# A change to a kernel

A Trainium2 kernel in Tile. Each change is traced through the code before it is run; then its result is given, and at the end why.

## The inputs

From the reference program:

~~~python
kernel_name = 'mk_recurrent_d1_jaxref_r2_63b9a3'
_drawn_inputs = setup_inputs
def setup_inputs(seed: int=0):
    np.random.seed(seed)
    _w = jnp.asarray
    def _L0_attn_setup():
        import jax, jax.numpy as jnp
        import numpy as np
        import math
        B, L, D, N = (8, 2048, 512, 16)
        key = jax.random.key(seed)
        k1, k2, k3, k4, k5, k6 = jax.random.split(key, 6)
        return {'x': jax.random.normal(k1, (B, L, D), dtype=jnp.float32), 'delta': jax.random.normal(k2, (D, N, 1), dtype=jnp.float32), 'alpha': jax.random.normal(k3, (D, N, 1), dtype=jnp.float32), 'beta': jax.random.normal(k4, (D, N, 1), dtype=jnp.float32), 'gamma': jax.random.normal(k5, (D, N), dtype=jnp.float32), 'omega': jax.random.normal(k6, (D,), dtype=jnp.float32)}
    _L0_attn_in = _L0_attn_setup()
    def _L0_ffn_setup():
        import jax, jax.numpy as jnp
        import numpy as np
        D_MODEL = 512
        NUM_EXPERTS = 8
        TOP_K = 2
        key = jax.random.key(seed)
        ks = jax.random.split(key, 5)
        scale = 1.0 / np.sqrt(D_MODEL)
        x = jax.random.normal(ks[0], (4, 1024, D_MODEL), dtype=jnp.float32)
        We = jax.random.uniform(ks[1], (NUM_EXPERTS, D_MODEL, D_MODEL), jnp.float32, -scale, scale)
        be = jax.random.uniform(ks[2], (NUM_EXPERTS, D_MODEL), jnp.float32, -scale, scale)
        Wg = jax.random.uniform(ks[3], (NUM_EXPERTS, D_MODEL), jnp.float32, -scale, scale)
        bg = jax.random.uniform(ks[4], (NUM_EXPERTS,), jnp.float32, -scale, scale)
        return {'x': x, 'We': We, 'be': be, 'Wg': Wg, 'bg': bg}
    _L0_ffn_in = _L0_ffn_setup()
    _d = {'L0_attn_x': _L0_attn_in['x'], 'L0_attn_delta': _L0_attn_in['delta'], 'L0_attn_alpha': _L0_attn_in['alpha'], 'L0_attn_beta': _L0_attn_in['beta'], 'L0_attn_gamma': _L0_attn_in['gamma'], 'L0_attn_omega': _L0_attn_in['omega'], 'L0_ffn_We': _L0_ffn_in['We'], 'L0_ffn_be': _L0_ffn_in['be'], 'L0_ffn_Wg': _L0_ffn_in['Wg'], 'L0_ffn_bg': _L0_ffn_in['bg']}
    _x0 = _d['L0_attn_x']
    _d['L0_attn_x'] = jax.random.normal(jax.random.fold_in(jax.random.key(seed), 1), (2, 4096, 512), dtype=_x0.dtype)
    del _x0
    return _d
def setup_inputs(seed=0):
    import zlib
    import numpy as np
    out = dict(_drawn_inputs(seed))
    spreads = {}
    factors = {'L0_ffn_be': 4.592}
    for name, (base, spread) in spreads.items():
        noise = np.random.default_rng([zlib.crc32(name.encode()), seed]).standard_normal(out[name].shape)
        drawn = base * np.exp(spread * noise) if base else spread * noise
        out[name] = jnp.asarray(drawn.astype(out[name].dtype))
    for name, factor in factors.items():
        out[name] = (out[name] * factor).astype(out[name].dtype)
    return out
~~~

## The kernel

This version passes the check below. Parts that the changes do not touch are left out, as marked.

~~~python
from contextlib import ExitStack
import concourse.bass as bass
import concourse.tile as tile
from concourse import mybir
from concourse.masks import make_identity
from concourse._compat import with_exitstack
FP = mybir.dt.float32
BF = mybir.dt.bfloat16
U32 = mybir.dt.uint32
I32 = mybir.dt.int32
AF = mybir.ActivationFunctionType
ALU = mybir.AluOpType
AX = mybir.AxisListType
P = 128
EPS = 1e-5
SX = 4
DOUBLED = 2
TO_ACT = (0, 2)
IL = 2
AHEAD = 7
READY = 5
TURNED = 3
BEHIND = 2
EARLY = 2
NOWHERE = float(1 << 20)
class InOrder:
    def __init__(self, tc):
        self.tc = tc
        self.last = {}
        self.info = mybir.DependencyInfo(
            mybir.DependencyClass.NoSync, mybir.DependencyReason.SCHED_ONLY
        )
        for name in ("tensor", "vector", "scalar", "gpsimd", "sync"):
            setattr(self, name, InOrderEngine(self, getattr(tc.nc, name)))
    def follow(self, made):
        before = self.last.get(made.ins.engine)
        if before is not None:
            self.tc.add_manual_dep(made.ins, before.name, self.info, reason="in order")
        self.last[made.ins.engine] = made.ins
        return made
class InOrderEngine:
    def __init__(self, order, engine):
        self.order = order
        self.engine = engine
    def __getattr__(self, name):
        make = getattr(self.engine, name)
        return lambda *args, **kwargs: self.order.follow(make(*args, **kwargs))
@with_exitstack
def tile_ssm_then_moe(
    ctx: ExitStack,
    tc: tile.TileContext,
    x: bass.AP,
# ... lines 53 to 61 left out
):
    nc = tc.nc
    C, _, D = x_rev.shape
    T = C * P
    NE = w_e.shape[0]
    KD = D // P
    N = params.shape[2] * P // D
    GD = P // N
    G = D // GD
    CB = C // n_batch
    NT = C + NE - 1
    QD = D // 4
    GQ = QD // GD
    NR = 4
    NP = GD // NR
    NS = 4
    TB = 6
    H = P // 2
    NB2 = n_batch // 2
    PSUM = bass.MemoryType.PSUM
    const = ctx.enter_context(tc.tile_pool(name="const", bufs=1))
    dram = ctx.enter_context(tc.tile_pool(name="dram", bufs=1, space=bass.MemoryType.DRAM))
    k_dram = dram.tile([D // IL, 2 * H * IL], FP)
    s_dram = dram.tile([T, D + SX], FP)
    yx_dram = dram.tile([T, 2 * D], FP)
    ident = const.tile([P, P], FP)
    x_idx = [const.tile([P, NT], U32, name=f"x_idx{r}") for r in range(2)]
    o_idx = [const.tile([P, NT], U32, name=f"o_idx{r}") for r in range(2)]
    e_idx = [const.tile([P, NT], I32, name=f"e_idx{r}") for r in range(2)]
    eps = const.tile([P, 1], FP)
    io = InOrder(tc)
    make_identity(io, ident)
    sm = const.tile([P, 6, 12], FP)
    io.gpsimd.memset(eps, EPS)
    big = const.tile([P, 5, QD * C], FP)
    def bc(ap, *shape):
        return ap.to_broadcast(list(shape))
    w_sb = big[:, 1:3, :].rearrange("p i (e k d) -> p (i e) k d", k=KD, d=D)
    be_sb = big[:, 4, 0 : NE * D].rearrange("p (e d) -> p e d", d=D)
    spare = {4: NE * D, 3: 0, 0: 0}
    def buffers(n, region, width):
        at = spare[region]
        spare[region] = at + n * width
        assert spare[region] <= QD * C
        return [big[:, region, at + i * width : at + (i + 1) * width] for i in range(n)]
    FIRST = AHEAD + 1
    xn_b = buffers(2, 4, D)
    xnT_b = buffers(2, 4, D)
    yx_b = buffers(2, 4, 2 * D) + buffers(5, 3, 2 * D)
    sg_b = buffers(4, 3, D + SX)
    y_b = buffers(4, 0, D)
    g_b = buffers(3, 0, D)
    o_b = buffers(4, 0, D)
    x_b = buffers(5, 0, D)
    def gather(to, of, idx):
        io.gpsimd.indirect_dma_start(
            out=to, out_offset=None, in_=of,
            in_offset=bass.IndirectOffsetOnAxis(ap=idx, axis=0),
        )
    puts = []
    def scatter(to, r, j, of):
        put = io.gpsimd.indirect_dma_start(
            out=to, out_offset=bass.IndirectOffsetOnAxis(ap=o_idx[r][:, j : j + 1], axis=0),
            in_=of, in_offset=None, bounds_check=T - 1, oob_is_err=False,
        )
        for before in puts:
            tc.declare_no_dep(
                put.ins, before.ins, reason="each token has one slot: other rows"
            )
        puts.append(put)
    held_e = {}
    def experts_of(r, j, engine):
        n = 4
        key = (r, j // n, engine)
        if key not in held_e:
            j0 = j // n * n
            j1 = min(j0 + n, NT)
            _, held_e[key] = nc.values_load_multi_w_load_instructions(
                e_idx[r][0:1, j0:j1], engines=[engine], min_val=0, max_val=NE - 1,
                skip_runtime_bounds_check_because="a count of NE - 1 comparisons",
            )
        return held_e[key][j % n]
    work_list = [(r, j) for r in range(2) for j in range(NT)]
    def x_of(i):
        r, j = work_list[i]
        if r == 1 and j < FIRST:
            return x_b[j]
        return yx_b[i % len(yx_b)][:, D : 2 * D]
    def fetch(i):
        r, j = work_list[i]
        if r == 0 or j < FIRST:
            gather(x_of(i), x, x_idx[r][:, j : j + 1])
        if r == 1:
            gather(sg_b[j % len(sg_b)], s_dram[:, :], x_idx[r][:, j : j + 1])
    def fetch_first(i):
        r, j = work_list[i]
        gather(yx_b[i % len(yx_b)], yx_dram[:, :], x_idx[r][:, j : j + 1])
    def mean_of(i):
        m = sm[:, i % 6, :]
        io.vector.bn_stats(m[:, 0:6], x_of(i))
        io.vector.bn_aggr(m[:, 6:8], m[:, 0:6])
        io.scalar.activation(m[:, 8:9], m[:, 7:8], AF.Sqrt, bias=eps)
    def normalise(i):
        r, j = work_list[i]
        if r == 0:
            m = sm[:, i % 6, :]
            io.vector.reciprocal(m[:, 8:9], m[:, 8:9])
            mean, rstd = m[:, 6:7], m[:, 8:9]
        else:
            sg = sg_b[j % len(sg_b)]
            shift, rstd = sg[:, D + 2 : D + 3], sg[:, D + 3 : D + 4]
            io.vector.tensor_scalar(
                xn_b[i % len(xn_b)], x_of(i), rstd, shift, ALU.mult, ALU.add
            )
            return
        io.vector.tensor_scalar(
            xn_b[i % len(xn_b)], x_of(i), mean, rstd, ALU.subtract, ALU.mult
        )
    def turn(i, pt):
        xn = xn_b[i % len(xn_b)]
        for k in range(KD):
            io.tensor.transpose(pt[:, k, :], xn[:, k * P : (k + 1) * P], ident)
        io.scalar.copy(xnT_b[i % len(xnT_b)], pt.rearrange("p k t -> p (k t)"))
    def expert(i, pe):
        r, j = work_list[i]
        e = experts_of(r, j, mybir.EngineType.PE)
        xnT = xnT_b[i % len(xnT_b)]
        for k in range(KD):
            io.tensor.matmul(
                pe, xnT[:, k * P : (k + 1) * P],
                w_sb[:, bass.ds(e, 1), k, :].rearrange("p e d -> p (e d)"),
                start=k == 0, stop=k == KD - 1,
            )
    def bias_of(i):
        r, j = work_list[i]
        e = experts_of(r, j, mybir.EngineType.DVE)
        return be_sb[:, bass.ds(e, 1), :].rearrange("p e d -> p (e d)")
    def weights_of(i):
        sg = sg_b[work_list[i][1] % len(sg_b)]
        return sg[:, D : D + 1], sg[:, D + 1 : D + 2]
    def end_first(i, pe):
        r, j = work_list[i]
        yx = yx_b[i % len(yx_b)]
        io.vector.tensor_add(yx[:, 0:D], pe, bias_of(i))
        scatter(yx_dram[:, :], r, j, yx)
    def take_first(i):
        w1, w2 = weights_of(i)
        io.scalar.activation(
            y_b[i % len(y_b)], yx_b[i % len(yx_b)][:, 0:D], AF.Copy, scale=w1
        )
    def add_bias(i):
        w1, w2 = weights_of(i)
        y = y_b[i % len(y_b)]
        io.vector.scalar_tensor_tensor(y, bias_of(i), w2, y, ALU.mult, ALU.add)
    def add_expert(i, pe):
        w1, w2 = weights_of(i)
        y = y_b[i % len(y_b)]
        io.vector.scalar_tensor_tensor(y, pe, w2, y, ALU.mult, ALU.add)
        io.scalar.activation(g_b[i % len(g_b)], y, AF.Silu)
    def put_out(i):
        r, j = work_list[i]
        g, o = g_b[i % len(g_b)], o_b[i % len(o_b)]
        io.vector.tensor_mul(g, g, sg_b[j % len(sg_b)][:, 0:D])
        io.vector.tensor_add(o, g, yx_b[i % len(yx_b)][:, D : 2 * D])
        scatter(out, r, j, o)
    with ExitStack() as ab:
        abc = ab.enter_context(tc.tile_pool(name="ab_const", bufs=1))
        xn = big[:, 0:4, :].rearrange("p i (d c) -> p (i d) c", c=C)
        xs = [big[:, i, :].rearrange("p (d c) -> p d c", c=C) for i in range(4)]
        steps = abc.tile([P, P + 1], FP)
        assert 2 * CB == C and NP * n_batch <= NE
        mask = abc.tile([P, NE, C], BF)
        carry = mask[:, 0 : NP * n_batch]
        lnq = abc.tile([P, G], FP)
        q_half = abc.tile([P, G], FP)
        coef_p = abc.tile([P, G, NP], FP)
        stats = abc.tile([P, C, 4], FP)
        gate_b = abc.tile([P, NE], FP)
        flip = abc.tile([P, P], FP)
        logits = abc.tile([P, C, NE], FP)
        toep_b = abc.tile([P, TB, GD, H], FP)
        came_b = abc.tile([P, NS * NP * 2 * C], FP)
        came = came_b.rearrange("p (i d s c) -> p i d s c", i=NS, d=NP, s=2)
        work = ab.enter_context(tc.tile_pool(name="ab_work", bufs=2))
        ps_w = ab.enter_context(tc.tile_pool(name="ps_w", bufs=1, space=PSUM))
        ps_y = ab.enter_context(tc.tile_pool(name="ps_y", bufs=NR + 2, space=PSUM))
        ps_r = ab.enter_context(tc.tile_pool(name="ps_r", bufs=1, space=PSUM))
        iota_e = abc.tile([P, NE], FP)
        iota_s = abc.tile([P, P], BF)
        token = abc.tile([P, C, 2], BF)
        iota_f = abc.tile([P, NT], FP)
        tri = abc.tile([P, P], BF)
        ones = abc.tile([P, P], BF)
        def toep_of(g, half):
            return toep_b[half * H : (half + 1) * H, g % TB].rearrange("p h t -> p (h t)")
        def load_toep(g):
            src = k_dram[g * GD // IL : (g + 1) * GD // IL, 0:H]
            io.sync.dma_start(
                out=toep_of(g, g % 2).rearrange("p (h t) -> p h t", h=GD // IL),
                in_=bass.AP(
                    src.tensor, src.offset, [[IL, H], [2 * H * IL, GD // IL], [1, H * IL]]
                ),
            )
            return toep_b[:, g % TB].rearrange("p h t -> p (h t)").rearrange(
                "p (h t i) -> p h i t", i=IL, t=H
            )
        def double_toep(g):
            copy = io.scalar.copy if g % NS in TO_ACT else io.gpsimd.tensor_copy
            copy(toep_of(g, 1 - g % 2), toep_of(g, g % 2))
        def powers_of(u):
            powers = work.tile([P, NS, P + 1], FP, tag="powers")
            for i in range(NS):
                g = u * NS + i
                io.scalar.activation(powers[:, i, :], steps, AF.Exp, scale=lnq[:, g : g + 1])
            return powers
        def decay_of(u, n):
            g = u * NS + 2 * n
            decay = work.tile([P, 2, NP * 2 * C], FP, tag="decay")
            for i in range(2):
                io.scalar.activation(
                    decay[:, i, :], carry.rearrange("p s c -> p (s c)"), AF.Copy,
                    scale=q_half[:, g + i : g + i + 1],
                )
            return decay
        def turn_powers(u, powers):
            pw = ps_w.tile([P, NS, P], FP, tag="hw", name="pw")
            for i in range(NS):
                io.tensor.transpose(pw[:, i, :], powers[:, i, 0:P], ident)
            w = work.tile([P, NS, P], FP, tag="w", bufs=1)
            io.scalar.copy(w, pw)
            return w
        def by_seq(ap):
            return ap.rearrange("p i d (b c) -> p (i d) b c", b=NB2)
        def states(u, w):
            gs = slice(u * NS, (u + 1) * NS)
            for s in range(2):
                half = slice(s * H, (s + 1) * H)
                ph = ps_y.tile([P, NS, NP, C], FP, tag="py", name="ph")
# ... lines 300 to 314 left out
        def scan(n, decay):
            two = came[:, 2 * n : 2 * n + 2].rearrange("p i d s c -> p (i d s c)")
            io.vector.tensor_tensor_scan(
                two, decay.rearrange("p i k -> p (i k)"), two, 0.0, ALU.mult, ALU.add
            )
        def banks():
            return [ps_y.tile([P, NS, NP, C], FP, tag="py", name=f"py{r}") for r in range(NR)]
        def from_states(u, pys, powers):
            for i in range(NS):
                for s in range(2):
                    for r in range(NR):
                        rows = slice(32 * r, 32 * r + 32)
                        io.tensor.matmul(
                            pys[r][s * H : (s + 1) * H, i], powers[rows, i, H + 1 : P + 1],
                            came[rows, i, :, s], start=False, stop=False,
                        )
        def from_chunks(u, i, pys, toep):
            g = u * NS + i
            for r in range(NR):
                for d in range(NP):
                    ch = r * NP + d
                    for s in range(2):
                        half = slice(s * H, (s + 1) * H)
                        io.tensor.matmul(
                            pys[r][half, i, d, :], toep[half, ch // IL, ch % IL],
                            xs[g // GQ][half, g % GQ * GD + ch, :],
                            start=i == 0 and d == 0, stop=i == NS - 1 and d == NP - 1,
                        )
        def outputs_end(u, sq, pys):
            to = sq.rearrange("p c (s i r d) -> p s r i d c", i=NS, r=NR, d=NP)
            for r in range(NR):
                copy = io.vector.tensor_copy if r == 1 else io.scalar.copy
                copy(to[:, u * NS % GQ // NS, r], pys[r])
        with ExitStack() as ph0:
            su = ph0.enter_context(tc.tile_pool(name="setup", bufs=1))
            xtp = ph0.enter_context(tc.tile_pool(name="xnT", bufs=2))
            LC = 4
            NQ = C // LC
            NX = 4
# ... lines 354 to 357 left out
            def load(q):
                io.sync.dma_start(
                    out=xt_b[q % NX], in_=x_rev[q * LC : (q + 1) * LC].rearrange("c p d -> p c d")
                )
            par = su.tile([P, 4, G], FP)
            om = su.tile([P, KD], FP)
            wg_sb = su.tile([P, KD, 32], FP)
# ... lines 365 to 377 left out
            own = su.tile([P, GD], FP)
# ... lines 379 to 392 left out
            pa = su.tile([P, 2, G], FP)
            q = su.tile([P, G], FP)
            coef = su.tile([P, G], FP)
# ... lines 396 to 399 left out
            def stats_of(q):
                st = xtp.tile([P, LC, 6], FP, tag="st")
                for i in range(LC):
                    io.vector.bn_stats(st[:, i, :], xt_b[q % NX][:, i, :])
                    io.vector.bn_aggr(stats[:, q * LC + i, 2:4], st[:, i, :])
            KT = D // IL // P
            NB = 4 * IL
# ... lines 407 to 437 left out
            k_ps = ps_r.tile([P, KT, IL, H], FP, tag="rt", name="k_ps")
# ... lines 439 to 456 left out
            own_p = su.tile([P, NP], FP)
# ... lines 458 to 463 left out
            def kernel_out():
                io.vector.tensor_copy(kp[:, :, :, H - 1 : 2 * H - 1], k_ps)
                io.vector.tensor_add(
                    kp[:, :, :, H - 1], kp[:, :, :, H - 1],
                    om.rearrange("p (k i) -> p k i", i=IL),
                )
                io.sync.dma_start(
                    out=k_dram.rearrange("(k p) m -> p k m", p=P),
                    in_=kp_flat.rearrange("p (k m) -> p k m", k=KT),
                )
            def root(q):
                rstd = stats[:, q * LC : (q + 1) * LC, 3]
                io.scalar.activation(rstd, rstd, AF.Sqrt, bias=eps)
            def rest(q):
                mean, rstd = (stats[:, q * LC : (q + 1) * LC, i] for i in (2, 3))
                io.vector.reciprocal(rstd, rstd)
                io.vector.scalar_tensor_tensor(mean, mean, -1.0, rstd, ALU.mult, ALU.mult)
            def apply(q, i, engine):
                c = q * LC + i
                shift, rstd = stats[:, c, 2:3], stats[:, c, 3:4]
                to, of = xn[:, :, c], xt_b[q % NX][:, i, :]
                if engine is io.scalar:
                    engine.activation(to, of, AF.Identity, bias=shift, scale=rstd)
                else:
                    engine.tensor_scalar(to, of, rstd, shift, ALU.mult, ALU.add)
            def turn_chunk(q, i):
                pt = ps_y.tile([P, KD, P], FP, tag="py", name="pt")
                for k in range(KD):
                    io.tensor.transpose(
                        pt[:, k, :], xn[:, k * P : (k + 1) * P, q * LC + i], ident
                    )
                io.scalar.copy(xt_b[q % NX][:, i, :], pt.rearrange("p k t -> p (k t)"))
            lqs_of = {}
            def gate(q):
                xnT = xt_b[q % NX].rearrange("p c (k t) -> p c k t", k=KD)
                lq = ps_y.tile([P, P], FP, tag="py", name="lq")
                for k in range(KD):
                    for i in range(LC):
                        io.tensor.matmul(
                            lq[32 * i : 32 * i + 32, :], wg_sb[:, k, :], xnT[:, i, k, :],
                            start=k == 0, stop=k == KD - 1,
                        )
                lqs_of[q] = xtp.tile([P, P], FP, tag="lqs", name="lqs")
                io.vector.tensor_copy(lqs_of[q], lq)
            def gate_end(q):
                lt = ps_y.tile([P, LC, 32], FP, tag="py", name="lt")
                io.tensor.transpose(lt.rearrange("p c j -> p (c j)"), lqs_of.pop(q), ident)
                io.vector.tensor_add(
                    logits[:, q * LC : (q + 1) * LC, :], lt[:, :, 0:NE],
                    bc(gate_b.unsqueeze(1), P, LC, NE),
                )
# ... lines 515 to 517 left out
            for q in range(NQ):
# ... lines 519 to 549 left out
                if q == 7:
# ... lines 551 to 560 left out
                    later = token[H:P, :, 1]
                    io.gpsimd.tensor_scalar(later, later, float(H), None, ALU.add)
                if q == 9:
                    io.gpsimd.memset(flip, 0.0)
                    for s in range(2):
                        io.gpsimd.affine_select(
                            out=flip, in_=flip, compare_op=ALU.not_equal, fill=1.0,
                            base=1 - H - s * P, pattern=[[1, P]], channel_multiplier=1,
                        )
                    io.vector.memset(ones, 1.0)
                    io.gpsimd.memset(tri, 1.0)
                    io.gpsimd.affine_select(
                        out=tri, in_=tri, compare_op=ALU.is_gt, fill=0.0,
                        base=0, pattern=[[1, P]], channel_multiplier=-1,
                    )
            for i in range(LC):
                turn_chunk(NQ - 1, i)
            for g in range(DOUBLED):
                double_toep(g)
            states(0, w.pop(0))
            for n in range(2):
                scan(n, decay.pop((0, n)))
                decay[1, n] = decay_of(1, n)
            w[1] = turn_powers(1, powers[1])
            pys0 = banks()
            from_chunks(0, 0, pys0, toeps.pop(0))
            toeps[TB - 1] = load_toep(TB - 1)
            double_toep(DOUBLED)
            gate_end(NQ - 2)
            gate(NQ - 1)
            from_chunks(0, 1, pys0, toeps.pop(1))
            toeps[TB] = load_toep(TB)
            double_toep(DOUBLED + 1)
            gate_end(NQ - 1)
        rt = ab.enter_context(tc.tile_pool(name="route", bufs=1))
        def rtile(name, shape=None, dt=FP):
            return rt.tile(shape or [P, C, NE], dt, name=name)
        lo, hi = rtile("lo", [P, 2, C], BF), rtile("hi", [P, 2, C], BF)
        te = rtile("te", [P, 4, NE])
        te_i = rtile("te_i", [P, NE], I32)
        ef = rtile("ef", [P, 2, NT])
        tmp = rtile("tmp")
        i32 = rtile("i32", [P, 2, C], I32)
        all_e = rtile("all_e", None, BF)
        tops = [None, rtile("top1", [P, C])]
        ohs = [None, rtile("oh1", None, BF)]
        before = [None, rtile("before1", None, BF)]
        placing = ab.enter_context(ExitStack())
        rt = placing.enter_context(tc.tile_pool(name="place", bufs=1))
        tops[0] = rtile("top0", [P, C])
        ohs[0] = rtile("oh0", None, BF)
        before[0] = rtile("before0", None, BF)
        def top2(r):
            top, oh, first = tops[r], ohs[r], lo[:, r, :]
            io.vector.tensor_reduce(top, logits, AX.X, ALU.max)
            io.vector.tensor_tensor(oh, logits, bc(top.unsqueeze(2), P, C, NE), ALU.is_equal)
            io.vector.scalar_tensor_tensor(
                tmp, oh, -float(NE), bc(iota_e.unsqueeze(1), P, C, NE), ALU.mult, ALU.add
            )
            io.vector.tensor_reduce(first, tmp, AX.X, ALU.min)
            io.vector.tensor_scalar(first, first, float(NE), None, ALU.add)
            io.vector.tensor_tensor(
                oh, bc(iota_e.unsqueeze(1), P, C, NE), bc(first.unsqueeze(2), P, C, NE),
                ALU.is_equal,
            )
            if r == 0:
                io.vector.scalar_tensor_tensor(
                    logits, oh, -3.0e38, logits, ALU.mult, ALU.add
                )
            else:
                io.vector.tensor_sub(stats[:, :, 1], tops[1], tops[0])
        def less():
            io.scalar.activation(stats[:, :, 1], stats[:, :, 1], AF.Exp)
        def weights():
            w1, w2 = stats[:, :, 0], stats[:, :, 1]
            io.vector.tensor_scalar(w1, w2, 1.0, None, ALU.add)
            io.vector.reciprocal(w1, w1)
            io.vector.tensor_mul(w2, w1, w2)
        by_e = all_e.rearrange("p c e -> p (c e)").rearrange("p (e c) -> p e c", e=NE)
        upto = logits.rearrange("p c e -> p (c e)").rearrange("p (e c) -> p e c", e=NE)
        def count_all(r):
            tot = ps_w.tile([P, C, NE], FP, tag="hw", name=f"tot{r}")
            io.tensor.matmul(
                tot.rearrange("p c e -> p (c e)"), ones, ohs[r].rearrange("p c e -> p (c e)"),
                start=True, stop=True,
            )
            io.scalar.copy(by_e, tot.rearrange("p c e -> p e c"))
        def count_before(r):
            pre = ps_w.tile([P, C, NE], FP, tag="hw", name=f"pre{r}")
            io.tensor.matmul(
                pre.rearrange("p c e -> p (c e)"), tri, ohs[r].rearrange("p c e -> p (c e)"),
                start=True, stop=True,
            )
            io.scalar.copy(before[r], pre)
        def count(r):
            io.vector.tensor_tensor_scan(
                upto.rearrange("p e c -> p (e c)"), mask.rearrange("p e c -> p (e c)"),
                by_e.rearrange("p e c -> p (e c)"), 0.0, ALU.mult, ALU.add,
            )
            n_t, ends, starts, one = (te[:, i, :] for i in range(4))
            io.vector.tensor_scalar(te_i, upto[:, :, C - 1], float(P - 1), None, ALU.add)
            io.vector.tensor_scalar(te_i, te_i, 7, None, ALU.arith_shift_right)
            io.vector.tensor_copy(n_t, te_i)
            io.vector.memset(one, 1.0)
            io.vector.tensor_tensor_scan(ends, one, n_t, 0.0, ALU.mult, ALU.add)
            io.vector.tensor_sub(starts, ends, n_t)
            io.vector.tensor_scalar(starts, starts, float(P), None, ALU.mult)
            row = ef[:, 0, :]
            io.vector.memset(row, 0.0)
            for e in range(NE - 1):
                io.vector.scalar_tensor_tensor(
                    row, iota_f, ends[:, e : e + 1], row, ALU.is_ge, ALU.add
                )
            io.vector.tensor_copy(e_idx[r], row)
            io.vector.tensor_sub(upto, upto, by_e)
            io.vector.tensor_add(upto, upto, bc(starts.unsqueeze(2), P, NE, C))
        def place(r):
            slot = tops[r]
            io.vector.tensor_add(tmp, before[r], upto.rearrange("p e c -> p c e"))
            io.vector.tensor_mul(tmp, tmp, ohs[r])
            io.vector.tensor_reduce(slot, tmp, AX.X, ALU.add)
            io.vector.tensor_copy(i32[:, 0, :], slot)
            io.vector.tensor_scalar(i32[:, 1, :], i32[:, 0, :], 127, None, ALU.bitwise_and)
            io.vector.tensor_copy(lo[:, r, :], i32[:, 1, :])
            io.vector.tensor_scalar(i32[:, 1, :], i32[:, 0, :], 7, None, ALU.arith_shift_right)
            io.vector.tensor_copy(hi[:, r, :], i32[:, 1, :])
        def first_placed():
            placing.close()
            pool["made"] = ab.enter_context(tc.tile_pool(name="made", bufs=2))
        pool, tabs, made = {}, {}, []
        BC = 4
        def make(r, b):
            cs = slice(b * BC, (b + 1) * BC)
            rt2 = pool["made"]
            at = rt2.tile([P, BC, P], BF, tag="at")
            io.vector.tensor_tensor(
                at, bc(iota_s.unsqueeze(1), P, BC, P), bc(lo[:, r, cs].unsqueeze(2), P, BC, P),
                ALU.is_equal,
            )
            hot = rt2.tile([P, BC, NT], BF, tag="hot", bufs=1)
            io.vector.tensor_tensor(
                hot, bc(iota_s[:, 0:NT].unsqueeze(1), P, BC, NT),
                bc(hi[:, r, cs].unsqueeze(2), P, BC, NT), ALU.is_equal,
            )
            val = rt2.tile([P, BC, 2, NT], BF, tag="val")
            io.gpsimd.tensor_tensor(
                val, bc(hot.unsqueeze(2), P, BC, 2, NT),
                bc(token[:, cs, :].unsqueeze(3), P, BC, 2, NT), ALU.mult,
            )
            made.append((r, b, at, val))
        def put():
            r, b, at, val = made.pop(0)
            if b == 0:
                tabs[r] = ps_r.tile([P, 2, NT], FP, tag="rt", name=f"tab{r}")
            for j in range(BC):
                c = b * BC + j
                io.tensor.matmul(
                    tabs[r].rearrange("p f j -> p (f j)"), at[:, j, :],
                    val[:, j].rearrange("p f j -> p (f j)"), start=c == 0, stop=c == C - 1,
                )
        def table_end(r):
            ts = tabs[r]
            row, none = ef[:, 0, :], ef[:, 1, :]
            io.vector.tensor_copy(none, ts[:, 1, :])
            io.vector.scalar_tensor_tensor(row, ts[:, 0, :], float(H), none, ALU.mult, ALU.add)
            io.vector.tensor_scalar(x_idx[r], row, float(-H), 0.0, ALU.add, ALU.max)
            io.vector.tensor_scalar(
                none, ts[:, 0, :], 0.0, NOWHERE + H, ALU.is_equal, ALU.mult
            )
            io.vector.scalar_tensor_tensor(
                o_idx[r], row, float(-H), none, ALU.add, ALU.add
            )
        def keep_stats():
            ps = ps_w.tile([P, C, SX], FP, tag="hw", name="ps_stats")
            io.tensor.matmul(
                ps.rearrange("p c v -> p (c v)"), flip, stats.rearrange("p c v -> p (c v)"),
                start=True, stop=True,
            )
            io.scalar.copy(stats, ps)
            for s in range(2):
                half = slice(s * H, (s + 1) * H)
                io.sync.dma_start(out=s_rows[s][:, :, D : D + SX], in_=stats[half])
        s_rows = s_dram.rearrange("(s c t) v -> s t c v", s=2, t=H)
        w_all = big[:, 1:3, :].rearrange("p i (e k d) -> p (i e) k d", k=KD, d=D)
        def load_expert(e, half):
            ks = slice(half * KD // 2, (half + 1) * KD // 2)
            io.sync.dma_start(
                out=w_all[:, e, ks], in_=w_e[e].rearrange("(k p) h -> p k h", p=P)[:, ks]
            )
        def load_bias(e):
            io.sync.dma_start(out=be_sb[:, e, :], in_=b_e[:, e, :].to_broadcast([P, D]))
        def turn_early(i):
            turn(i, ps_y.tile([P, KD, P], FP, tag="py", name="pt"))
        NC = 16
        def sq_of(qi):
            return big[:, (4, 0, 4, 0)[qi], :].rearrange("p (c d) -> p c d", d=QD)
        def store(qi, part):
            h, n = part % 2, part // 2
            cs = slice(n * C * 2 // NC, (n + 1) * C * 2 // NC)
            io.sync.dma_start(
                out=s_rows[h][:, cs, D * qi // 4 : D * (qi + 1) // 4],
                in_=sq_of(qi)[h * H : (h + 1) * H, cs],
            )
        between = {}
        def at(n, f, *args):
            between.setdefault(n, []).append((f, args))
        at(2, top2, 0)
        at(3, top2, 1)
        at(4, less)
        at(6, count_all, 0)
        at(6, count, 0)
        at(7, count_before, 0)
        at(7, place, 0)
        at(8, first_placed)
        at(10, weights)
        at(11, count_before, 1)
        at(12, keep_stats)
        NM = C // BC
        for r in range(2):
            slots = [g for g in range(39 if r else 10, G - 2) if g % NS != 1]
            for b in range(NM):
                n = slots[b]
                at(n, make, r, b)
                at(n + 2, put)
            at(n + 2, table_end, r)
        at(34, count_all, 1)
        at(34, count, 1)
        at(36, place, 1)
        for part in range(NC):
            for qi in range(2):
                at(GQ * (qi + 1) + part, store, qi, part)
            at(GQ * 3 + part // 2, store, 2, part)
        for e in range(NE):
            for half in range(2):
                n = 2 * e + half
                at(GQ * 2 + 1 + 2 * n if n < NE else GQ * 3 + n, load_expert, e, half)
            at(GQ * 3 + NC // 2 + e // 2, load_bias, e)
        for i in range(EARLY):
# ... lines 799 to 801 left out
            at(G - 1, turn_early, i)
        first_of_group = (put, count_all, count_before)
        NU = G // NS
        for u in range(NU):
            pys = banks() if u else pys0
            late = 0 if u else 1
            for i in range(2 * late, NS):
                g = u * NS + i
                if g + TB - 1 < G:
                    toeps[g + TB - 1] = load_toep(g + TB - 1)
                if i == 1 + late:
                    from_states(u, pys, powers.pop(u))
                    if u + 2 < NU:
                        powers[u + 2] = powers_of(u + 2)
                    if u + 1 < NU:
                        states(u + 1, w.pop(u + 1))
                        for n in range(2):
                            scan(n, decay.pop((u + 1, n)))
                            if u + 2 < NU:
                                decay[u + 2, n] = decay_of(u + 2, n)
                todo = between.pop(g, [])
                for f, args in todo:
                    if f in first_of_group:
                        f(*args)
                if i == 3 and u + 2 < NU:
                    w[u + 2] = turn_powers(u + 2, powers[u + 2])
                from_chunks(u, i, pys, toeps.pop(g))
                if g + DOUBLED < G:
                    double_toep(g + DOUBLED)
                for f, args in todo:
                    if f not in first_of_group:
                        f(*args)
            outputs_end(u, sq_of(u * NS // GQ), pys)
        assert not between, between
        for part in range(NC):
            store(3, part)
    with ExitStack() as cc:
        mp = cc.enter_context(tc.tile_pool(name="more", bufs=1))
        ps_t = cc.enter_context(tc.tile_pool(name="ps_t2", bufs=2, space=PSUM))
        ps_e = cc.enter_context(tc.tile_pool(name="ps_e", bufs=6, space=PSUM))
        def more(n, width, name):
            return [mp.tile([P, width], FP, name=f"{name}{i}") for i in range(n)]
        xn_b += more(2, D, "xn")
# ... lines 845 to 851 left out
        ready, turned, ended, held = EARLY, EARLY, 0, {}
        def make_ready(upto, before_ends):
            nonlocal ready
            for i in range(ready, min(upto, n - 1) + 1):
                if before_ends:
                    if i < NT:
                        mean_of(i)
                else:
                    normalise(i)
                    ready = i + 1
        late = list(range(NT, NT + AHEAD + 1))
        for before_ends in (True, False):
            make_ready(2, before_ends)
        for i in range(n + 1):
            if i + AHEAD < n:
                fetch(i + AHEAD)
            to_be = i + 3 + min((i + 1) // 2, READY - 3)
            make_ready(to_be, True)
            ends = range(ended, i - (BEHIND if i < n - 2 else 1) + 1)
            ended = max(ended, ends.stop)
            for e in ends:
                if e < NT:
                    end_first(e, held.pop(e))
                elif e == ends[0]:
                    add_expert(e, held.pop(e))
            if ended >= NT:
                for ii in late[: 3 if len(late) > AHEAD else 1]:
                    late.remove(ii)
                    fetch_first(ii)
                if i + AHEAD < n:
                    fetch_first(i + AHEAD)
            make_ready(to_be, False)
            for ii in range(turned, min(i + 2 + (i >= 4), n - 1) + 1):
                turn(ii, ps_t.tile([P, KD, P], FP, name="pt"))
                turned = ii + 1
            if i < n:
                held[i] = ps_e.tile([P, D], FP, tag="pe", name="pe")
                expert(i, held[i])
            if ended == NT and ends:
                take_first(NT)
                add_bias(NT)
                take_first(NT + 1)
            for e in ends:
                if e >= NT:
                    if e > ends[0]:
                        add_expert(e, held.pop(e))
                    if e + 1 < n:
                        add_bias(e + 1)
# ... lines 900 to 905 left out
):
# ... lines 907 to 910 left out
    B, L, D = x.shape
    N = np.asarray(L0_attn_gamma).shape[-1]
    NE = np.asarray(L0_ffn_We).shape[0]
    C, KD = B * L // P, D // P
    def by_state(a):
        return np.asarray(a).reshape(D * N // P, P).T
    arrays = {
        "x": x.reshape(C * P, D),
# ... lines 919 to 934 left out
    args = [
        nc.dram_tensor(k, a.shape, mybir.dt.from_np(a.dtype), kind="ExternalInput").ap()
        for k, a in arrays.items()
    ]
    args.append(nc.dram_tensor("out_0", (C * P, D), FP, kind="ExternalOutput").ap())
# ... lines 940 to 944 left out
~~~

## The check

Each version is built for the chip and then run in the instruction-level simulator with its race detector on. The run must end, and the outputs must be finite and agree with the reference within bounds. A version can fail by a data race, a semaphore race, a deadlock, NaN or inf, wrong values, a read of memory that it has not written, or a refusal by the build. The simulator fills memory that was never written with NaN and refuses most reads of bytes that still belong to an earlier tile. Tile gives a tile its slot at its first write; tiles of one tag take their slots in the order in which the code first writes them, while other ready work may be reordered; a deadlock over slots is found when the kernel is built.

## Change 1, to the kernel above

~~~diff
--- before.py
+++ after.py
@@ -20,6 +20,7 @@
 AHEAD = 7
 READY = 5
 TURNED = 3
+TABLES = 8
 BEHIND = 2
 EARLY = 2
 NOWHERE = float(1 << 20)
@@ -89,6 +90,11 @@
     o_idx = [const.tile([P, NT], U32, name=f"o_idx{r}") for r in range(2)]
     e_idx = [const.tile([P, NT], I32, name=f"e_idx{r}") for r in range(2)]
     eps = const.tile([P, 1], FP)
+    lo = const.tile([P, 2, C], BF)
+    hi = const.tile([P, 2, C], BF)
+    iota_s = const.tile([P, P], BF)
+    token = const.tile([P, C, 2], BF)
+    ef = const.tile([P, 2, NT], FP)
     io = InOrder(tc)
     make_identity(io, ident)
     sm = const.tile([P, 6, 12], FP)
@@ -224,6 +230,43 @@
         io.vector.tensor_mul(g, g, sg_b[j % len(sg_b)][:, 0:D])
         io.vector.tensor_add(o, g, yx_b[i % len(yx_b)][:, D : 2 * D])
         scatter(out, r, j, o)
+    tabs, made = {}, []
+    BC = 4
+    NM = C // BC
+    def make(r, b, buffers_of):
+        cs = slice(b * BC, (b + 1) * BC)
+        at, hot, val = buffers_of(b)
+        io.vector.tensor_tensor(
+            at, bc(iota_s.unsqueeze(1), P, BC, P), bc(lo[:, r, cs].unsqueeze(2), P, BC, P),
+            ALU.is_equal,
+        )
+        io.vector.tensor_tensor(
+            hot, bc(iota_s[:, 0:NT].unsqueeze(1), P, BC, NT),
+            bc(hi[:, r, cs].unsqueeze(2), P, BC, NT), ALU.is_equal,
+        )
+        io.gpsimd.tensor_tensor(
+            val, bc(hot.unsqueeze(2), P, BC, 2, NT),
+            bc(token[:, cs, :].unsqueeze(3), P, BC, 2, NT), ALU.mult,
+        )
+        made.append((r, b, at, val))
+    def put(table):
+        r, b, at, val = made.pop(0)
+        if b == 0:
+            tabs[r] = table.tile([P, 2, NT], FP, tag="rt", name=f"tab{r}")
+        for j in range(BC):
+            c = b * BC + j
+            io.tensor.matmul(
+                tabs[r].rearrange("p f j -> p (f j)"), at[:, j, :],
+                val[:, j].rearrange("p f j -> p (f j)"), start=c == 0, stop=c == C - 1,
+            )
+    def table_end(r):
+        ts = tabs[r]
+        row, none = ef[:, 0, :], ef[:, 1, :]
+        io.vector.tensor_copy(none, ts[:, 1, :])
+        io.vector.scalar_tensor_tensor(row, ts[:, 0, :], float(H), none, ALU.mult, ALU.add)
+        io.vector.tensor_scalar(x_idx[r], row, float(-H), 0.0, ALU.add, ALU.max)
+        io.vector.tensor_scalar(none, ts[:, 0, :], 0.0, NOWHERE + H, ALU.is_equal, ALU.mult)
+        io.vector.scalar_tensor_tensor(o_idx[r], row, float(-H), none, ALU.add, ALU.add)
     with ExitStack() as ab:
         abc = ab.enter_context(tc.tile_pool(name="ab_const", bufs=1))
         xn = big[:, 0:4, :].rearrange("p i (d c) -> p (i d) c", c=C)
@@ -247,8 +290,6 @@
         ps_y = ab.enter_context(tc.tile_pool(name="ps_y", bufs=NR + 2, space=PSUM))
         ps_r = ab.enter_context(tc.tile_pool(name="ps_r", bufs=1, space=PSUM))
         iota_e = abc.tile([P, NE], FP)
-        iota_s = abc.tile([P, P], BF)
-        token = abc.tile([P, C, 2], BF)
         iota_f = abc.tile([P, NT], FP)
         tri = abc.tile([P, P], BF)
         ones = abc.tile([P, P], BF)
@@ -595,34 +636,35 @@
         rt = ab.enter_context(tc.tile_pool(name="route", bufs=1))
         def rtile(name, shape=None, dt=FP):
             return rt.tile(shape or [P, C, NE], dt, name=name)
-        lo, hi = rtile("lo", [P, 2, C], BF), rtile("hi", [P, 2, C], BF)
         te = rtile("te", [P, 4, NE])
         te_i = rtile("te_i", [P, NE], I32)
-        ef = rtile("ef", [P, 2, NT])
         tmp = rtile("tmp")
+        upto_t = rtile("upto")
         i32 = rtile("i32", [P, 2, C], I32)
         all_e = rtile("all_e", None, BF)
-        tops = [None, rtile("top1", [P, C])]
-        ohs = [None, rtile("oh1", None, BF)]
-        before = [None, rtile("before1", None, BF)]
-        placing = ab.enter_context(ExitStack())
-        rt = placing.enter_context(tc.tile_pool(name="place", bufs=1))
-        tops[0] = rtile("top0", [P, C])
-        ohs[0] = rtile("oh0", None, BF)
-        before[0] = rtile("before0", None, BF)
-        def top2(r):
-            top, oh, first = tops[r], ohs[r], lo[:, r, :]
-            io.vector.tensor_reduce(top, logits, AX.X, ALU.max)
-            io.vector.tensor_tensor(oh, logits, bc(top.unsqueeze(2), P, C, NE), ALU.is_equal)
+        oh = rtile("oh", None, BF)
+        before = rtile("before", None, BF)
+        tops = [rtile(f"top{r}", [P, C]) for r in range(2)]
+        slot_f = rtile("slot", [P, C])
+        made_p = ab.enter_context(tc.tile_pool(name="made", bufs=2))
+        def top_a(r):
+            io.vector.tensor_reduce(tops[r], logits, AX.X, ALU.max)
+            io.vector.tensor_tensor(
+                oh, logits, bc(tops[r].unsqueeze(2), P, C, NE), ALU.is_equal
+            )
+        def top_b(r):
             io.vector.scalar_tensor_tensor(
                 tmp, oh, -float(NE), bc(iota_e.unsqueeze(1), P, C, NE), ALU.mult, ALU.add
             )
-            io.vector.tensor_reduce(first, tmp, AX.X, ALU.min)
+            io.vector.tensor_reduce(lo[:, r, :], tmp, AX.X, ALU.min)
+        def top_c(r):
+            first = lo[:, r, :]
             io.vector.tensor_scalar(first, first, float(NE), None, ALU.add)
             io.vector.tensor_tensor(
                 oh, bc(iota_e.unsqueeze(1), P, C, NE), bc(first.unsqueeze(2), P, C, NE),
                 ALU.is_equal,
             )
+        def top_d(r):
             if r == 0:
                 io.vector.scalar_tensor_tensor(
                     logits, oh, -3.0e38, logits, ALU.mult, ALU.add
@@ -637,27 +679,28 @@
             io.vector.reciprocal(w1, w1)
             io.vector.tensor_mul(w2, w1, w2)
         by_e = all_e.rearrange("p c e -> p (c e)").rearrange("p (e c) -> p e c", e=NE)
-        upto = logits.rearrange("p c e -> p (c e)").rearrange("p (e c) -> p e c", e=NE)
+        upto = upto_t.rearrange("p c e -> p (c e)").rearrange("p (e c) -> p e c", e=NE)
         def count_all(r):
             tot = ps_w.tile([P, C, NE], FP, tag="hw", name=f"tot{r}")
             io.tensor.matmul(
-                tot.rearrange("p c e -> p (c e)"), ones, ohs[r].rearrange("p c e -> p (c e)"),
+                tot.rearrange("p c e -> p (c e)"), ones, oh.rearrange("p c e -> p (c e)"),
                 start=True, stop=True,
             )
             io.scalar.copy(by_e, tot.rearrange("p c e -> p e c"))
         def count_before(r):
             pre = ps_w.tile([P, C, NE], FP, tag="hw", name=f"pre{r}")
             io.tensor.matmul(
-                pre.rearrange("p c e -> p (c e)"), tri, ohs[r].rearrange("p c e -> p (c e)"),
+                pre.rearrange("p c e -> p (c e)"), tri, oh.rearrange("p c e -> p (c e)"),
                 start=True, stop=True,
             )
-            io.scalar.copy(before[r], pre)
-        def count(r):
+            io.scalar.copy(before, pre)
+        n_t, ends, starts, one = (te[:, i, :] for i in range(4))
+        row = ef[:, 0, :]
+        def count_a(r):
             io.vector.tensor_tensor_scan(
                 upto.rearrange("p e c -> p (e c)"), mask.rearrange("p e c -> p (e c)"),
                 by_e.rearrange("p e c -> p (e c)"), 0.0, ALU.mult, ALU.add,
             )
-            n_t, ends, starts, one = (te[:, i, :] for i in range(4))
             io.vector.tensor_scalar(te_i, upto[:, :, C - 1], float(P - 1), None, ALU.add)
             io.vector.tensor_scalar(te_i, te_i, 7, None, ALU.arith_shift_right)
             io.vector.tensor_copy(n_t, te_i)
@@ -665,71 +708,35 @@
             io.vector.tensor_tensor_scan(ends, one, n_t, 0.0, ALU.mult, ALU.add)
             io.vector.tensor_sub(starts, ends, n_t)
             io.vector.tensor_scalar(starts, starts, float(P), None, ALU.mult)
-            row = ef[:, 0, :]
-            io.vector.memset(row, 0.0)
-            for e in range(NE - 1):
+        def count_b(r):
+            io.vector.tensor_sub(upto, upto, by_e)
+            io.vector.tensor_add(upto, upto, bc(starts.unsqueeze(2), P, NE, C))
+        def tiles_of(r, es):
+            if es[0] == 0:
+                io.vector.memset(row, 0.0)
+            for e in es:
                 io.vector.scalar_tensor_tensor(
                     row, iota_f, ends[:, e : e + 1], row, ALU.is_ge, ALU.add
                 )
-            io.vector.tensor_copy(e_idx[r], row)
-            io.vector.tensor_sub(upto, upto, by_e)
-            io.vector.tensor_add(upto, upto, bc(starts.unsqueeze(2), P, NE, C))
-        def place(r):
-            slot = tops[r]
-            io.vector.tensor_add(tmp, before[r], upto.rearrange("p e c -> p c e"))
-            io.vector.tensor_mul(tmp, tmp, ohs[r])
-            io.vector.tensor_reduce(slot, tmp, AX.X, ALU.add)
-            io.vector.tensor_copy(i32[:, 0, :], slot)
-            io.vector.tensor_scalar(i32[:, 1, :], i32[:, 0, :], 127, None, ALU.bitwise_and)
+            if es[-1] == NE - 2:
+                io.vector.tensor_copy(e_idx[r], row)
+        def place_a(r):
+            io.vector.tensor_add(tmp, before, upto.rearrange("p e c -> p c e"))
+            io.vector.tensor_mul(tmp, tmp, oh)
+        def place_b(r):
+            slot = i32[:, 0, :]
+            io.vector.tensor_reduce(slot_f, tmp, AX.X, ALU.add)
+            io.vector.tensor_copy(slot, slot_f)
+            io.vector.tensor_scalar(i32[:, 1, :], slot, 127, None, ALU.bitwise_and)
             io.vector.tensor_copy(lo[:, r, :], i32[:, 1, :])
-            io.vector.tensor_scalar(i32[:, 1, :], i32[:, 0, :], 7, None, ALU.arith_shift_right)
+            io.vector.tensor_scalar(i32[:, 1, :], slot, 7, None, ALU.arith_shift_right)
             io.vector.tensor_copy(hi[:, r, :], i32[:, 1, :])
-        def first_placed():
-            placing.close()
-            pool["made"] = ab.enter_context(tc.tile_pool(name="made", bufs=2))
-        pool, tabs, made = {}, {}, []
-        BC = 4
-        def make(r, b):
-            cs = slice(b * BC, (b + 1) * BC)
-            rt2 = pool["made"]
-            at = rt2.tile([P, BC, P], BF, tag="at")
-            io.vector.tensor_tensor(
-                at, bc(iota_s.unsqueeze(1), P, BC, P), bc(lo[:, r, cs].unsqueeze(2), P, BC, P),
-                ALU.is_equal,
-            )
-            hot = rt2.tile([P, BC, NT], BF, tag="hot", bufs=1)
-            io.vector.tensor_tensor(
-                hot, bc(iota_s[:, 0:NT].unsqueeze(1), P, BC, NT),
-                bc(hi[:, r, cs].unsqueeze(2), P, BC, NT), ALU.is_equal,
-            )
-            val = rt2.tile([P, BC, 2, NT], BF, tag="val")
-            io.gpsimd.tensor_tensor(
-                val, bc(hot.unsqueeze(2), P, BC, 2, NT),
-                bc(token[:, cs, :].unsqueeze(3), P, BC, 2, NT), ALU.mult,
-            )
-            made.append((r, b, at, val))
-        def put():
-            r, b, at, val = made.pop(0)
-            if b == 0:
-                tabs[r] = ps_r.tile([P, 2, NT], FP, tag="rt", name=f"tab{r}")
-            for j in range(BC):
-                c = b * BC + j
-                io.tensor.matmul(
-                    tabs[r].rearrange("p f j -> p (f j)"), at[:, j, :],
-                    val[:, j].rearrange("p f j -> p (f j)"), start=c == 0, stop=c == C - 1,
-                )
-        def table_end(r):
-            ts = tabs[r]
-            row, none = ef[:, 0, :], ef[:, 1, :]
-            io.vector.tensor_copy(none, ts[:, 1, :])
-            io.vector.scalar_tensor_tensor(row, ts[:, 0, :], float(H), none, ALU.mult, ALU.add)
-            io.vector.tensor_scalar(x_idx[r], row, float(-H), 0.0, ALU.add, ALU.max)
-            io.vector.tensor_scalar(
-                none, ts[:, 0, :], 0.0, NOWHERE + H, ALU.is_equal, ALU.mult
-            )
-            io.vector.scalar_tensor_tensor(
-                o_idx[r], row, float(-H), none, ALU.add, ALU.add
-            )
+        def made_in(b):
+            return [
+                made_p.tile([P, BC, P], BF, tag="at", name="at"),
+                made_p.tile([P, BC, NT], BF, tag="hot", name="hot", bufs=1),
+                made_p.tile([P, BC, 2, NT], BF, tag="val", name="val"),
+            ]
         def keep_stats():
             ps = ps_w.tile([P, C, SX], FP, tag="hw", name="ps_stats")
             io.tensor.matmul(
@@ -764,28 +771,25 @@
         between = {}
         def at(n, f, *args):
             between.setdefault(n, []).append((f, args))
-        at(2, top2, 0)
-        at(3, top2, 1)
-        at(4, less)
-        at(6, count_all, 0)
-        at(6, count, 0)
-        at(7, count_before, 0)
-        at(7, place, 0)
-        at(8, first_placed)
-        at(10, weights)
-        at(11, count_before, 1)
-        at(12, keep_stats)
-        NM = C // BC
-        for r in range(2):
-            slots = [g for g in range(39 if r else 10, G - 2) if g % NS != 1]
-            for b in range(NM):
-                n = slots[b]
-                at(n, make, r, b)
-                at(n + 2, put)
-            at(n + 2, table_end, r)
-        at(34, count_all, 1)
-        at(34, count, 1)
-        at(36, place, 1)
+        low, high = range(NE // 2), range(NE // 2, NE - 1)
+        for r, ns in enumerate(((2, 4, 6, 7, 8, 8, 9, 10, 11, 12, 14, 15),
+                                (15, 18, 19, 22, 23, 23, 24, 26, 27, 31, 34, 35))):
+            parts = (
+                (top_a, r), (top_b, r), (top_c, r), (top_d, r), (count_all, r), (count_a, r),
+                (count_before, r), (count_b, r), (place_a, r), (place_b, r),
+                (tiles_of, r, low), (tiles_of, r, high),
+            )
+            for n, part in zip(ns, parts):
+                at(n, *part)
+        at(24, less)
+        at(39, weights)
+        at(42, keep_stats)
+        slots = [n for n in range(14, G - 2) if n % NS in (0, 2)]
+        for b in range(NM):
+            n = slots[b]
+            at(n, make, 0, b, made_in)
+            at(n + 2, put, ps_r)
+        at(n + 2, table_end, 0)
         for part in range(NC):
             for qi in range(2):
                 at(GQ * (qi + 1) + part, store, qi, part)
@@ -838,7 +842,8 @@
     with ExitStack() as cc:
         mp = cc.enter_context(tc.tile_pool(name="more", bufs=1))
         ps_t = cc.enter_context(tc.tile_pool(name="ps_t2", bufs=2, space=PSUM))
-        ps_e = cc.enter_context(tc.tile_pool(name="ps_e", bufs=6, space=PSUM))
+        ps_e = cc.enter_context(tc.tile_pool(name="ps_e", bufs=5, space=PSUM))
+        ps_tab = cc.enter_context(tc.tile_pool(name="ps_tab", bufs=1, space=PSUM))
         def more(n, width, name):
             return [mp.tile([P, width], FP, name=f"{name}{i}") for i in range(n)]
         xn_b += more(2, D, "xn")
@@ -859,6 +864,13 @@
                 else:
                     normalise(i)
                     ready = i + 1
+        def made_in_spare(b):
+            low, high = (buf.bitcast(BF) for buf in (y_b[b % 2], g_b[b % 2]))
+            return [
+                low[:, 0 : BC * P].rearrange("p (c t) -> p c t", c=BC),
+                low[:, BC * P : BC * (P + NT)].rearrange("p (c t) -> p c t", c=BC),
+                high[:, 0 : BC * 2 * NT].rearrange("p (c f t) -> p c f t", c=BC, f=2),
+            ]
         late = list(range(NT, NT + AHEAD + 1))
         for before_ends in (True, False):
             make_ready(2, before_ends)
@@ -881,12 +893,18 @@
                 if i + AHEAD < n:
                     fetch_first(i + AHEAD)
             make_ready(to_be, False)
+            if 0 <= i - TABLES < NM:
+                make(1, i - TABLES, made_in_spare)
             for ii in range(turned, min(i + 2 + (i >= 4), n - 1) + 1):
                 turn(ii, ps_t.tile([P, KD, P], FP, name="pt"))
                 turned = ii + 1
             if i < n:
                 held[i] = ps_e.tile([P, D], FP, tag="pe", name="pe")
                 expert(i, held[i])
+            if 0 <= i - TABLES - 2 < NM:
+                put(ps_tab)
+                if i - TABLES - 2 == NM - 1:
+                    table_end(1)
             if ended == NT and ends:
                 take_first(NT)
                 add_bias(NT)
~~~

### Trace

1. Diff in order.
 - `TABLES = 8`: a new constant.
 - `const` gains `lo`, `hi`, `iota_s`, `token`, `ef`. These live for the whole kernel.
 - `make`, `put`, `table_end`, `tabs`, `made`, `BC`, `NM` move to function scope. `make` takes a buffer function, `put` a PSUM pool.
 - `ab_const` loses `iota_s` and `token`.
 - `route` loses `lo`, `hi`, `ef`, gains `upto` and `slot`, and now holds one `oh`, one `before`, two `tops`. Pool `place` and its early close go. `made` opens directly.
 - `top2`, `count`, `place` are cut into parts with new slots in `between`.
 - Round 1's table is built in the last phase, from `y_b`/`g_b` bytes. `ps_e` drops to 5 banks and `ps_tab` takes 1.

2. Sizes. x is (2, 4096, 512), so T = 8192, C = 64, KD = 4, NE = 8, N = 16, GD = 8, G = 64, QD = 128, GQ = 16, NP = 2, NT = 71, NM = 16. `carry` checks: `mask[:, 0:4]` is 4·64 = 256 elements = NP·2·C.

3. Round 0 order in the parts. `top_a` 2, `top_b` 4, `top_c` 6, `top_d` 7, `count_all`/`count_a` 8, `count_before` 9, `count_b` 10, `place_a` 11, `place_b` 12, tiles 14 and 15. `count_all` is in `first_of_group`, so at 8 it precedes `count_a`. Each part reads what an earlier part wrote: `place_a` reads `before` (9) and `upto` (10). The first `make` at 14 follows `hi[:, 0]` at 12. Closed by the `ns` tuples.

4. Does round 1 overwrite anything round 0 still needs? `top_a(1)` at 15 rewrites `oh`, last read by `place_a(0)` at 11. `count_a(1)` at 23 rewrites `te`, last read by `tiles_of(0, high)` at 15. `logits` is no longer aliased by `upto`, so the masked logits survive from 7 until 15. `tops[0]` survives to `top_d(1)` at 22 because the slot goes to `slot_f`. `lo[:, 1]` is separate from `lo[:, 0]`. No conflict in values.

5. `ef` row 0: `tiles_of(1)` uses it at 34 and 35. `slots` is the even numbers from 14, so b = 15 lands at 44 and `table_end(0)` at 46. The two uses do not interleave. `less` at 24 follows 22; `weights` 39 and `keep_stats` 42 follow in order.

6. Last phase, round 1. `make(1, b)` at i = 8..23, `put` at 10..25, `table_end(1)` at 25. `made_in_spare` alternates two buffers, and put b precedes make b+2 only at the same i = b + 10: there the `make` call is written before `put`. So is the buffer of b overwritten by make(b+2) before put(b) reads it?

7. Working it: at i = 10, `if 0 <= i - TABLES < NM` runs `make(1, 2, ...)` into `y_b[0]` and `g_b[0]`. Later in the same trip `put(ps_tab)` pops the entry for b = 0, whose `at` and `val` are views of the same `y_b[0]` and `g_b[0]`. These are plain slices of `big`, not pool tiles, so no slot protects them. Program order is then write b = 2, read for b = 0: the matmuls for b = 0 use b = 2's one-hot data. At i = 11, b = 1 reads b = 3's data, and so on; at i = 24 and 25 nothing is rewritten, so b = 14 and 15 are right and each counted twice. Tokens of blocks 0 and 1 would be missing from table 1, and `x_idx[1]`, `o_idx[1]` would be wrong. The program would not pass if it is built and run.

8. In the first phase the same pairing is `at(n, make, ...)` and `at(n + 2, put, ...)`, with slots two apart. There `put` is in `first_of_group` and runs before `make` at the same g, so the two `bufs=2` slots suffice. The fault of step 7 is confined to the last phase.

9. Does the build reach that far? Space while `made` is open, in bytes per partition, each tile rounded to 32.
 - `const` before: ident 512, six index tiles 1728, eps 32, sm 288, big 5·8192·4 = 163840; sum 166400.
 - `ab_const` before: 544 + 1024 + 256 + 256 + 512 + 1024 + 32 + 512 + 2048 + 12288 + 4096 + 32 + 256 + 256 + 288 + 256 + 256 = 23936.
 - `ab_work`: powers 2·2080, decay 2·2048, w 2048; sum 10304.
 - `route` before: 256 + 256 + 128 + 32 + 576 + 2048 + 512 + 1024 + 256 + 1024 + 1024 = 7136. `made`: at 2·1024, hot 576, val 2·1152; sum 4928.
 The old peak is 166400 + 23936 + 10304 + 7136 + 4928 = 212704. The Trainium skill's SBUF page gives 224 KiB active less 16 KiB of descriptor scratch, 212992. The passing version fits with 288 to spare.

10. New peak. `const` gains 256·4 + 576 = 1600, `ab_const` loses 512. `route` is te 128, te_i 32, tmp 2048, upto 2048, i32 512, all_e 1024, oh 1024, before 1024, tops 512, slot 256 = 8608. `made` is still 4928. Total 166400 + 1600 + 23424 + 10304 + 8608 + 4928 = 215264, which is 2272 over 212992. Without rounding: 215100, still over by 2108.

11. Could something release space? `setup` and `xnT` are closed before `route` opens. The old `placing.close()` let `made` take over `place`'s 2304 bytes; without that reuse the old sum would have been 215008, also over. The new text drops the reuse and its `upto` tile cancels the saving on `oh` and `before`. All pools counted are entered on `ab`, `made_p` included, and `ab` closes only after the loop. Nothing printed frees bytes. Omitted lines can only add tiles to these pools, not shrink them.

12. PSUM, for completeness: last phase 2 + 5 + 1 = 8 banks, and `tab1` is 568 bytes in one bank. Views: low needs 512 + 284 = 796 of 1024 bf16, high 568 of 1024. `gpsimd.tensor_tensor` touches SBUF only. These close.

13. Weighing. Two faults: the space overflow of about 2.2 KiB, met while building, and the overwritten spare buffers of step 7, which would give wrong indices at run time. The build comes first, and its sum does not depend on the schedule. The forecast is a refusal for lack of SBUF; if the limit were looser than the stated one, the outcome would be a run with wrong indices.

Verdict before the run: the build refuses it (chance of passing: 2 in 100).

### Result

The version was refused by the build.

~~~text
ValueError: Not enough space for pool "made" with 4.8125 kb per partition, max_allocated=0 in MemoryType.SB. There was 2.4375 kb per partition left
  Pool allocated at kernel.py:649
  line 959, in kernel: tile_ssm_then_moe(tc, *args, n_batch=B)
~~~

## Trying a fix

Step 10 found it: pool "made" asks 4.8125 kb (4928 bytes) at line 649, against 2.4375 kb (2496) left, so 2432 bytes must go. Single `made` slots and `tops` placed in unused `stats` columns free 2688. Step 7's overwrite goes by writing `put` before `make`.

~~~diff
--- before.py
+++ after.py
@@ -645,7 +645,7 @@
         oh = rtile("oh", None, BF)
         before = rtile("before", None, BF)
-        tops = [rtile(f"top{r}", [P, C]) for r in range(2)]
+        tops = [stats[:, :, r] for r in range(2)]
         slot_f = rtile("slot", [P, C])
-        made_p = ab.enter_context(tc.tile_pool(name="made", bufs=2))
+        made_p = ab.enter_context(tc.tile_pool(name="made", bufs=1))
         def top_a(r):
             io.vector.tensor_reduce(tops[r], logits, AX.X, ALU.max)
@@ -894,6 +894,4 @@
                     fetch_first(i + AHEAD)
             make_ready(to_be, False)
-            if 0 <= i - TABLES < NM:
-                make(1, i - TABLES, made_in_spare)
             for ii in range(turned, min(i + 2 + (i >= 4), n - 1) + 1):
                 turn(ii, ps_t.tile([P, KD, P], FP, name="pt"))
@@ -906,4 +904,6 @@
                 if i - TABLES - 2 == NM - 1:
                     table_end(1)
+            if 0 <= i - TABLES < NM:
+                make(1, i - TABLES, made_in_spare)
             if ended == NT and ends:
                 take_first(NT)
~~~

`made` needs 2752 bytes against 3008 left. Each `put` at n + 2 precedes the next `make` there, so one slot suffices. `stats` columns 0 and 1 hold the maxima until the difference at 22 and the weights at 39. In the last phase `put` now reads a spare pair before its rewrite. The main risk is the last phase's space, since `const` grew by 1600 bytes and the left-out lines likely add buffers to `more`; passing is still likelier. Chance of passing: 77 in 100.

The patched version was refused by the build.

~~~text
ValueError: Not enough space for pool "more" with 44.1875 kb per partition, max_allocated=0 in MemoryType.SB. There was 43.78125 kb per partition left
  Pool allocated at kernel.py:843
  line 959, in kernel: tile_ssm_then_moe(tc, *args, n_batch=B)
~~~

### A second try, on top of the first

The first fault is gone: "made" fits. A second one, hidden behind it, shows in the last phase. Pool "more" asks 44.1875 kb (45248 bytes) at line 843 and 43.78125 kb (44832) is left, 416 bytes short. By then `ab` is closed, so only `const` stands below; change 1 added 1600 bytes to it, and `ef = const.tile([P, 2, NT], FP)` is 576 of them. A repair has to take at least 416 out of `const`. `ef` is scratch: its rows need not outlive each use, unlike `lo`, `hi`, `iota_s` and `token`, which the late `make` reads. Round 0 can keep it in `route`. Round 1 can use `y_b[0]` in `table_end(1)`, after `put` has read block 14 there; block 15 lies in `y_b[1]`.

~~~diff
--- before.py
+++ after.py
@@ -95,5 +95,4 @@
     iota_s = const.tile([P, P], BF)
     token = const.tile([P, C, 2], BF)
-    ef = const.tile([P, 2, NT], FP)
     io = InOrder(tc)
     make_identity(io, ident)
@@ -260,5 +259,5 @@
                 val[:, j].rearrange("p f j -> p (f j)"), start=c == 0, stop=c == C - 1,
             )
-    def table_end(r):
+    def table_end(r, ef):
         ts = tabs[r]
         row, none = ef[:, 0, :], ef[:, 1, :]
@@ -639,4 +638,5 @@
         te = rtile("te", [P, 4, NE])
         te_i = rtile("te_i", [P, NE], I32)
+        ef = rtile("ef", [P, 2, NT])
         tmp = rtile("tmp")
         upto_t = rtile("upto")
@@ -790,5 +790,5 @@
             at(n, make, 0, b, made_in)
             at(n + 2, put, ps_r)
-        at(n + 2, table_end, 0)
+        at(n + 2, table_end, 0, ef)
         for part in range(NC):
             for qi in range(2):
@@ -903,5 +903,5 @@
                 put(ps_tab)
                 if i - TABLES - 2 == NM - 1:
-                    table_end(1)
+                    table_end(1, y_b[0][:, 0 : 2 * NT].rearrange("p (f j) -> p f j", f=2))
             if 0 <= i - TABLES < NM:
                 make(1, i - TABLES, made_in_spare)
~~~

`more` now has 45408 bytes for its 45248, 160 to spare. While `ab` is open the 576 bytes only move from `const` to `route`, so "made" keeps its 256 spare. The view needs 142 of 512 fp32 columns, and `take_first` first writes a `y_b` buffer long after trip 25. What remains is a run that has not yet been seen: the rescheduled parts, the `bitcast` views or a race could still fail. Chance of passing: 80 in 100.

The patched version passed the check.

The runs confirm that both pools now fit and that the outputs agree with the reference; the patched version was not run on a chip. It cures the refusals. Single slots for `made` give up overlap: `make` must wait for the previous block's `put`. No run tested the `put` move alone. "A repair has to take at least 416 out of `const`" is too narrow: a smaller `more` would also do.

## Why change 1 failed

A pool fits only if its bytes and those of every pool still open stay within the partition. That rule decides both refusals, each at another moment.

While `ab` is open, the change raises what is held when `made` opens by 2560 bytes: `const` gains 1600, `ab_const` loses 512, and `route` grows from 7136 to 8608. Before the change a `made` of the same size fitted because `placing.close()` first gave back the 2304 bytes of `top0`, `oh0` and `before0`. The change removes that release.

In the last phase `ab` is closed and its saving no longer counts, but the whole growth of `const` does. Before the change `lo`, `hi`, `iota_s`, `token` and `ef` lay in pools that closed with `ab`. A tile moved to the longest-lived pool has to be paid for in every later phase.

On a chip. The build refuses this version, so no program exists and nothing reaches a chip.

The trace in hindsight. The forecast was right. Step 10 decided it, with the right pool and cause.

Step 10's "2272 over 212992" is false: the message gives 4928 − 2496 = 2432. Step 13's "about 2.2 KiB" is likewise 2.375 KiB. The tile sums recount correctly, so 160 bytes come from something not printed. The second message agrees: 168000 bytes of `const` and 44832 left make 212832. If the passing kernel has the same limit, step 9's "288 to spare" is 128; its own margin was not printed. Step 11's "All pools counted are entered on `ab`" is false for `const`, which is entered on `ctx`; it stays open longer still, so that sum is not touched.

Step 12 took only PSUM for the last phase, and step 13's "Two faults" missed a third: `more` no longer fits above the larger `const`. Its size rests on left-out lines, but the growth beneath it was printed.

Step 7's fault, `make` rewriting `y_b[0]` and `g_b[0]` before `put` reads them at i = 10, stands in the code but was never run. The patched version lacks it: `put(ps_tab)` now precedes `make`.

To carry over. When a change moves tiles to a longer-lived pool or drops a pool that was closed early, sum every pool open when the next one is allocated; a lost release counts as growth. Repeat the sum for each later phase, where the shorter-lived pools are gone and the moved tiles are not. When spare buffers are reused by index, check that the read of the old entry is written before the write of the new one, within one trip as well.
